# A change to a kernel

A Trainium2 kernel in Tile. Each change is traced through the code before it is run; then its result is given, and at the end why.

## The inputs

From the reference program:

~~~python
kernel_name = 'mk_sandwich_d1_jaxref_r4_da72ca'
_drawn_inputs = setup_inputs
def setup_inputs(seed: int=0):
    np.random.seed(seed)
    _w = jnp.asarray
    def _L0_attn_setup():
        import jax, jax.numpy as jnp
        import numpy as np
        DIM = 256
        DIM_HEAD = 64
        HEADS = DIM // DIM_HEAD
        B, N = (2, 512)
        LN_EPS = 1e-05
        RMS_EPS = 1e-08
        def _rmsnorm(x, gamma):
            d = x.shape[-1]
            norm = jnp.linalg.norm(x, axis=-1, keepdims=True) * d ** (-0.5)
            return x / jnp.maximum(norm, RMS_EPS) * gamma
        def _layernorm(x, gamma, beta):
            mu = jnp.mean(x, axis=-1, keepdims=True)
            var = jnp.var(x, axis=-1, keepdims=True)
            return (x - mu) * jax.lax.rsqrt(var + LN_EPS) * gamma + beta
        key = jax.random.key(seed)
        ks = jax.random.split(key, 8)
        s = DIM ** (-0.5)
        return {'x': jax.random.normal(ks[0], (B, N, DIM), dtype=jnp.float32), 'ln_gamma': jnp.ones((DIM,), jnp.float32), 'ln_beta': jnp.zeros((DIM,), jnp.float32), 'q_gamma': jnp.ones((DIM_HEAD,), jnp.float32), 'k_gamma': jnp.ones((DIM_HEAD,), jnp.float32), 'w_q': jax.random.normal(ks[1], (DIM, DIM), jnp.float32) * s, 'w_k': jax.random.normal(ks[2], (DIM, DIM), jnp.float32) * s, 'w_v': jax.random.normal(ks[3], (DIM, DIM), jnp.float32) * s, 'w_o': jax.random.normal(ks[4], (DIM, DIM), jnp.float32) * s, 'b_o': jnp.zeros((DIM,), jnp.float32)}
    _L0_attn_in = _L0_attn_setup()
    def _L0_ffn_setup():
        import jax, jax.numpy as jnp
        import numpy as np
        B, S, H, E = (2, 2048, 256, 8)
        SCALE = 0.5
        key = jax.random.key(seed)
        k1, k2 = jax.random.split(key)
        x = jax.random.normal(k1, (B, S, H), dtype=jnp.float32)
        gate_w = jax.random.normal(k2, (E, H), dtype=jnp.float32) * 0.02
        coeff = SCALE * (1.0 + 0.05 * jnp.arange(E, dtype=jnp.float32))
        expert_w = coeff[:, None, None] * jnp.eye(H, dtype=jnp.float32)
        return {'x': x, 'gate_w': gate_w, 'expert_w': expert_w}
    _L0_ffn_in = _L0_ffn_setup()
    _d = {'L0_attn_x': _L0_attn_in['x'], 'L0_attn_ln_gamma': _L0_attn_in['ln_gamma'], 'L0_attn_ln_beta': _L0_attn_in['ln_beta'], 'L0_attn_q_gamma': _L0_attn_in['q_gamma'], 'L0_attn_k_gamma': _L0_attn_in['k_gamma'], 'L0_attn_w_q': _L0_attn_in['w_q'], 'L0_attn_w_k': _L0_attn_in['w_k'], 'L0_attn_w_v': _L0_attn_in['w_v'], 'L0_attn_w_o': _L0_attn_in['w_o'], 'L0_attn_b_o': _L0_attn_in['b_o'], 'L0_ffn_gate_w': _L0_ffn_in['gate_w'], 'L0_ffn_expert_w': _L0_ffn_in['expert_w']}
    _x0 = _d['L0_attn_x']
    _d['L0_attn_x'] = jax.random.normal(jax.random.fold_in(jax.random.key(seed), 1), (2, 2048, 256), dtype=_x0.dtype)
    del _x0
    return _d
def setup_inputs(seed=0):
    import zlib
    import numpy as np
    out = dict(_drawn_inputs(seed))
    spreads = {'L0_attn_ln_gamma': (1.0, 0.2),
     'L0_attn_ln_beta': (0.0, 0.1),
     'L0_attn_q_gamma': (1.0, 0.2),
     'L0_attn_k_gamma': (1.0, 0.2),
     'L0_attn_b_o': (0.0, 0.1)}
    factors = {}
    for name, (base, spread) in spreads.items():
        noise = np.random.default_rng([zlib.crc32(name.encode()), seed]).standard_normal(out[name].shape)
        drawn = base * np.exp(spread * noise) if base else spread * noise
        out[name] = jnp.asarray(drawn.astype(out[name].dtype))
    for name, factor in factors.items():
        out[name] = (out[name] * factor).astype(out[name].dtype)
    return out
~~~

## The kernel

This version passes the check below. Parts that the changes do not touch are left out, as marked.

~~~python
from contextlib import ExitStack
import concourse.bass as bass
import concourse.tile as tile
from concourse import mybir
from concourse.masks import make_identity, make_upper_triangular
from concourse._compat import with_exitstack
F32 = mybir.dt.float32
I32 = mybir.dt.int32
U32 = mybir.dt.uint32
AF = mybir.ActivationFunctionType
ALU = mybir.AluOpType
AX = mybir.AxisListType
LN_EPS = 1e-5
RMS_EPS = 1e-8
GAMMA_MAX = 5.0
@with_exitstack
def kernel_body(
    ctx: ExitStack,
    tc: tile.TileContext,
    x: bass.AP,
    ln_gamma: bass.AP,
    ln_beta: bass.AP,
# ... lines 23 to 32 left out
):
    nc = tc.nc
    P = 128
    B, N, D = x.shape
    E = gate_w.shape[0]
    DH = q_gamma.shape[0]
    H = D // DH
    NCH = D // P
    NT = N // P
    NTT = B * NT
    KB = 512
    NKB = N // KB
    QT4 = KB // P
    XG = 4
    HP = P // DH
    const = ctx.enter_context(tc.tile_pool(name="const", bufs=1))
    store = ctx.enter_context(tc.tile_pool(name="store", bufs=1))
    x_f = x.rearrange("b n d -> (b n) d")
    out_f = out.rearrange("b n d -> (b n) d")
    xs = {}
    def load_x(g, pool, tag="xg", bufs=2):
        if pool:
            xs[g] = pool.tile([P, XG, D], F32, tag=tag, name=f"x{g}", bufs=bufs)
        else:
            xs[g] = xs[g - 2]
        nc.sync.dma_start(
            out=xs[g],
            in_=x_f[g * XG * P : (g + 1) * XG * P, :].rearrange("(c p) d -> p c d", p=P),
        )
    def x_tile(t):
        return xs[t // XG][:, t % XG, :]
    gq_all = const.tile([P, DH], F32, tag="gq_all", name="gq_all")
    gk_all = const.tile([P, DH], F32, tag="gk_all", name="gk_all")
# ... lines 66 to 68 left out
    def load_raw(raw, src, name, eng=nc.scalar):
        w = raw.tile([P, NCH, D], F32, tag="wraw", name=name)
        eng.dma_start(out=w, in_=src.rearrange("(c p) i -> p c i", p=P))
        return w
    g_ln = const.tile([P, NCH], F32, tag="g_ln", name="g_ln")
    b_ln = const.tile([P, NCH], F32, tag="b_ln", name="b_ln")
# ... lines 75 to 78 left out
    raw = early.enter_context(tc.tile_pool(name="raw_w", bufs=2))
    wq_raw = load_raw(raw, w_q, "wq_raw")
    wk_raw = load_raw(raw, w_k, "wk_raw")
    ident = const.tile([P, P], F32, tag="ident", name="ident")
    make_identity(nc, ident)
    eps = const.tile([P, 1], F32, tag="eps", name="eps")
    nc.gpsimd.memset(eps, LN_EPS)
    mhalf = const.tile([P, 2 * H], F32, tag="mhalf", name="mhalf")
    nc.gpsimd.memset(mhalf, -0.5)
    ones = const.tile([P, 1], F32, tag="ones", name="ones")
    nc.gpsimd.memset(ones, 1.0)
    eidx = const.tile([P, E], F32, tag="eidx", name="eidx")
    for e in range(E):
        nc.gpsimd.memset(eidx[:, e : e + 1], float(e - E))
    g_q = const.tile([P, 1], F32, tag="g_q", name="g_q")
    g_k = const.tile([P, 1], F32, tag="g_k", name="g_k")
# ... lines 95 to 97 left out
    bo = const.tile([P, D], F32, tag="bo", name="bo")
    nc.gpsimd.dma_start(out=bo, in_=b_o.partition_broadcast(P))
    gate_raw = const.tile([E, D], F32, tag="gate_raw", name="gate_raw")
    nc.gpsimd.dma_start(out=gate_raw, in_=gate_w)
    gqk = const.tile([P, DH], F32, tag="gqk", name="gqk")
    nc.vector.tensor_tensor(gqk, gq_all, gk_all, ALU.mult)
    gqk2 = const.tile([P, DH], F32, tag="gqk2", name="gqk2")
    nc.vector.tensor_tensor(gqk2, gqk, gqk, ALU.mult)
    gmx2 = const.tile([P, 1], F32, tag="gmx2", name="gmx2")
    nc.vector.tensor_reduce(gmx2, gqk2, AX.X, ALU.max)
    bounded = const.tile([P, 1], I32, tag="bounded", name="bounded")
    nc.vector.tensor_scalar(bounded, gmx2, GAMMA_MAX**2, None, ALU.is_le)
    bound = const.tile([P, 1], F32, tag="bound", name="bound")
    nc.scalar.activation(bound, gmx2, AF.Sqrt, scale=float(DH))
    nbound = const.tile([P, 1], F32, tag="nbound", name="nbound")
    nc.vector.tensor_scalar(nbound, bound, -1.0, None, ALU.mult)
    wqkT = const.tile([P, NCH, 2, D], F32, tag="wqkT", name="wqkT")
    wvT = const.tile([P, NCH, D], F32, tag="wvT", name="wvT")
    woT = const.tile([P, NCH, D], F32, tag="woT", name="woT")
    gateT = const.tile([P, NCH, E], F32, tag="gateT", name="gateT")
    def turn_weight(w, pt, dst):
        for ic in range(NCH):
            for oc in range(NCH):
                nc.tensor.transpose(
                    pt[:, ic * NCH + oc, :], w[:, oc, ic * P : (ic + 1) * P], ident
                )
        nc.vector.tensor_copy(dst, pt.rearrange("p (i o) c -> p i (o c)", i=NCH))
    psum_w = early.enter_context(
        tc.tile_pool(name="psum_w", bufs=2, space=bass.MemoryType.PSUM)
    )
    for i, (w, name) in enumerate(((wq_raw, "pt_wq"), (wk_raw, "pt_wk"))):
        pt = psum_w.tile([P, KB // P, P], F32, tag="ps_w", name=name)
        turn_weight(w, pt, wqkT[:, :, i, :])
    early.close()
    def turn_gate(pt):
        for ic in range(NCH):
            nc.tensor.transpose(
                pt[:, ic, :E], gate_raw[:, ic * P : (ic + 1) * P], ident[:E, :E]
            )
        nc.vector.tensor_copy(gateT, pt[:, :NCH, :E])
    def choose(small, pg, t, pick=None):
        top = small.tile([P, 1], F32, tag="top", name=f"top{t}")
        nc.vector.tensor_reduce(top, pg, AX.X, ALU.max)
        tied = small.tile([P, E], F32, tag="tied", name=f"tied{t}")
        nc.vector.scalar_tensor_tensor(tied, pg, top, eidx, ALU.is_equal, ALU.mult)
        first = small.tile([P, 1], F32, tag="first", name=f"first{t}")
        nc.vector.tensor_reduce(first, tied, AX.X, ALU.min)
        if pick is None:
            pick = small.tile([P, E], F32, tag="pick", name=f"pick{t}")
        nc.vector.tensor_scalar(pick, eidx, first, None, ALU.is_equal)
        return pick
    def bounded_path():
        psum = path.enter_context(
            tc.tile_pool(name="psum_b", bufs=1, space=bass.MemoryType.PSUM)
        )
        raw = path.enter_context(tc.tile_pool(name="raw_b", bufs=2))
        wv_raw = load_raw(raw, w_v, "wv_raw", nc.sync)
        wo_raw = load_raw(raw, w_o, "wo_raw", nc.sync)
        small = path.enter_context(tc.tile_pool(name="small_b", bufs=8))
        kv = path.enter_context(tc.tile_pool(name="kv", bufs=2))
# ... lines 158 to 167 left out
        wk = path.enter_context(tc.tile_pool(name="wk", bufs=2))
        route = path.enter_context(tc.tile_pool(name="route", bufs=1))
        dram = path.enter_context(
            tc.tile_pool(name="dram", bufs=1, space=bass.MemoryType.DRAM)
        )
        weTd = dram.tile([E, P, NCH, D], F32, tag="weTd", name="weTd")
        g_q8 = route.tile([P, 1], F32, tag="g_q8", name="g_q8")
        before = route.tile([P, P], F32, tag="before", name="before")
        allones = route.tile([P, P], F32, tag="allones", name="allones")
        col = route.tile([P, P], F32, tag="col", name="col")
        col128 = route.tile([P, NT + E], F32, tag="col128", name="col128")
        token = route.tile([P, NT], F32, tag="token", name="token")
        def four(ps):
            return ps.rearrange("p (a c) -> p a c", c=P)
        def turn_values():
            turn_weight(wv_raw, four(ps_m("pt_wv")), wvT)
            yield
        def turn_rest():
            nc.gpsimd.tensor_scalar(g_q8, g_q, DH**-0.5, None, ALU.mult)
            yield
            turn_weight(wo_raw, four(ps_m("pt_wo")), woT)
            turn_gate(four(ps_m("pt_gate")))
            yield
        def tables():
            make_upper_triangular(nc, before, 1.0, diag=False)
            nc.gpsimd.memset(allones, 1.0)
            for r, step, per_partition in ((col, 1, 0), (col128, P, 0), (token, P, 1)):
                nc.gpsimd.iota(
                    r,
                    [[step, r.shape[-1]]],
                    base=0,
                    channel_multiplier=per_partition,
                    allow_small_or_imprecise_dtypes=True,
                )
            yield
        def ps_m(name):
            return psum.tile([P, KB], F32, tag="ps_m", name=name, bufs=3)
        def ps_s(name):
            return psum.tile([P, HP, KB], F32, tag="ps_s", name=name, bufs=2)
        def rsqrt(dst, src, scale, shift, op):
            n = src.shape[-1]
            t = small.tile([P, 2 * H], F32, tag="rs_t", name="rs_t")
            nc.vector.tensor_scalar(t[:, :n], src, scale, shift, ALU.mult, op)
            nc.gpsimd.tensor_tensor(dst, t[:, :n], mhalf[:, :n], ALU.pow)
        def moments(src, name):
            st = small.tile([P, nc.vector.BN_STATS_DIM], F32, tag="st", name=f"st_{name}")
            nc.vector.bn_stats(st, src)
            mv = small.tile([P, nc.vector.BN_AGGR_DIM], F32, tag="mv", name=f"mv_{name}")
            nc.vector.bn_aggr(mv, st)
            rs = small.tile([P, 1], F32, tag="rs", name=f"rs_{name}")
            return mv, rs
        def norm(src, name, shift=None):
            mv, rs = moments(src, name)
            if shift is None:
                shift = small.tile([P, 1], F32, tag="shift", name=f"shift_{name}")
            if attending:
                rsqrt(rs, mv[:, 1:2], 1.0, LN_EPS, ALU.add)
                nc.gpsimd.tensor_scalar(shift, mv[:, 0:1], rs, -1.0, ALU.mult, ALU.mult)
            else:
                sd = small.tile([P, 1], F32, tag="sd", name=f"sd_{name}")
                nc.scalar.activation(sd, mv[:, 1:2], AF.Sqrt, bias=eps)
                nc.vector.reciprocal(rs, sd)
                nc.vector.tensor_scalar(shift, mv[:, 0:1], rs, -1.0, ALU.mult, ALU.mult)
            return rs, shift
        class Batch:
            def __init__(self, b):
                self.b = b
                self.QT = [None] * NKB
                self.done = set()
                self.KT = kv.tile([P, NCH, N], F32, tag="KT", name=f"KT{b}")
                self.V = kv.tile([P, NT, D], F32, tag="V", name=f"V{b}")
        def project(bt, t):
# ... lines 240 to 244 left out
            xn = wk.tile([P, D], F32, tag="xn", name=f"xn_{n}")
# ... lines 246 to 252 left out
            xnT = wk.tile([P, NCH, P], F32, tag="xnT", name=f"xnT_{n}")
# ... lines 254 to 272 left out
            for c in range(NCH):
                nc.tensor.matmul(
                    pv[:, :D],
                    xnT[:, c, :],
# ... lines 277 to 280 left out
            qk = wk.tile([P, 2 * D], F32, tag="qk", name=f"qk_{n}", bufs=4)
            nc.scalar.copy(qk, pqk)
            nc.scalar.copy(bt.V[:, t, :], pv[:, :D])
            sq = wk.tile([P, 2 * D], F32, tag="sq", name=f"sq_{n}", bufs=1)
            nc.scalar.activation(sq, qk, AF.Square)
            yield
            ss = small.tile([P, 2 * H], F32, tag="ss", name=f"ss_{n}")
# ... lines 288 to 290 left out
            rn = small.tile([P, 2 * H], F32, tag="rn", name=f"rn_{n}")
# ... lines 292 to 294 left out
            nc.vector.tensor_tensor(
                qk3, qk3, rn.unsqueeze(2).to_broadcast([P, 2 * H, DH]), ALU.mult
            )
            yield
            pt = ps_m(f"pt_qk{n}")
            for c in range(2 * NCH):
                nc.tensor.transpose(
                    pt[:, c * P : (c + 1) * P], qk[:, c * P : (c + 1) * P], ident
                )
            cols = bass.ts(t, P)
            qb, j = divmod(t, QT4)
            if bt.QT[qb] is None:
                bt.QT[qb] = kv.tile([P, NCH, KB], F32, tag="QT", name=f"QT{n}", bufs=NKB + 1)
            pt3 = pt.rearrange("p (c n) -> p c n", n=P)
            qt = bt.QT[qb][:, :, bass.ts(j, P)]
            nc.scalar.activation(
                bt.KT[:, :, cols], pt3[:, NCH : 2 * NCH, :], AF.Copy, scale=g_k
            )
            if bt.b == 0:
                nc.vector.tensor_scalar(qt, pt3[:, :NCH, :], g_q8, None, ALU.mult)
            else:
                nc.scalar.activation(qt, pt3[:, :NCH, :], AF.Copy, scale=g_q8)
            bt.done.add(t)
            yield
        def expert_weights(e):
            w = load_raw(raw, expert_w[e], f"we_raw{e}")
            yield
            yield
            wt = raw.tile([P, NCH, D], F32, tag="wraw", name=f"weT{e}")
            turn_weight(w, four(ps_m(f"pt_we{e}")), wt)
            nc.sync.dma_start(out=weTd[e], in_=wt)
            yield
        weD = None
        ring = None
        ring_free = [True] * (NT // NCH)
        def load_experts():
            nonlocal weD, ring
            ring = kv.tile([P, NT, D], F32, tag="V", name="ring")
            weD = kv.tile([P, NCH, E, D], F32, tag="KT", name="weD")
            for e in range(E):
                nc.sync.dma_start(out=weD[:, :, e, :], in_=weTd[e])
            yield
        class Group:
            def __init__(self, name, n):
                self.name, self.T, self.S, self.met = name, n, n + E - 1, 0
                self.picks = route.tile([P, n, E], F32, tag=f"picks{name}", name=f"picks{name}")
                self.pos = route.tile([P, n], U32, tag=f"pos{name}", name=f"pos{name}")
                self.src = route.tile([P, self.S], U32, tag=f"src{name}", name=f"src{name}")
                self.exp = route.tile([P, self.S], I32, tag=f"exp{name}", name=f"exp{name}")
                self.away = route.tile([P, n], F32, tag=f"away{name}", name=f"away{name}")
                rows = dict(x2=n * P, x2n=n * P, fn=self.S * P)
                for k, v in rows.items():
                    setattr(self, k, dram.tile([v, D], F32, tag=k + name, name=k + name))
        def order(gr):
            T, S, n = gr.T, gr.S, gr.name
            ps = ps_m(f"rank{n}")
            picks = gr.picks.rearrange("p t e -> p (t e)")
            nc.tensor.matmul(ps[:, : T * E], before, picks, start=True, stop=True)
            nc.tensor.matmul(ps[:, P : P + T * E], allones, picks, start=True, stop=True)
            rank = ps[:, : T * E].rearrange("p (t e) -> p t e", e=E)
            count = ps[:, P : P + T * E].rearrange("p (t e) -> p t e", e=E)
            def te(name):
                return wk.tile([P, NT, E], F32, tag="te", name=f"{name}{n}", bufs=3)[:, :T, :]
            upto = te("count")
            nc.vector.tensor_copy(upto, count)
            k = 1
            while k < T:
                more = te(f"upto{k}_")
                nc.vector.tensor_copy(more[:, :k, :], upto[:, :k, :])
# ... lines 364 to 368 left out
            over = wk.tile([P, E, NT], F32, tag="over", name=f"over{n}", bufs=1)[:, :, :T]
# ... lines 370 to 375 left out
            tiles = small.tile([P, E], F32, tag="tiles", name=f"tiles{n}")
# ... lines 377 to 379 left out
            while k < E:
                more = small.tile([P, E], F32, tag="tiles", name=f"end{k}_{n}")
# ... lines 382 to 385 left out
            start = small.tile([P, E], F32, tag="start", name=f"start{n}")
# ... lines 387 to 390 left out
            nc.vector.scalar_tensor_tensor(
                w, start.unsqueeze(1).to_broadcast([P, T, E]), float(P), w, ALU.mult, ALU.add
            )
            nc.vector.tensor_tensor(w, w, gr.picks, ALU.mult)
            pos = small.tile([P, NT], F32, tag="pos", name=f"posf{n}", bufs=1)[:, :T]
            nc.vector.tensor_reduce(pos, w, AX.X, ALU.add)
            nc.vector.tensor_copy(gr.pos, pos)
            yield
            sl = wk.tile([P, NT + E, E - 1], F32, tag="over", name=f"sl{n}", bufs=1)[:, :S, :]
# ... lines 400 to 405 left out
            exp = small.tile([P, NT + E], F32, tag="exp", name=f"expf{n}", bufs=1)[:, :S]
            nc.vector.tensor_reduce(exp, sl, AX.X, ALU.add)
            nc.vector.tensor_copy(gr.exp, exp)
            ge = wk.tile([P, NT, NT + E], F32, tag="ge", name=f"ge{n}", bufs=1)[:, :T, : S + 1]
            nc.vector.tensor_tensor(
                ge,
                pos.unsqueeze(2).to_broadcast([P, T, S + 1]),
                col128[:, : S + 1].unsqueeze(1).to_broadcast([P, T, S + 1]),
                ALU.is_ge,
            )
            tile_1 = small.tile([P, NT], F32, tag="t1", name=f"t1{n}", bufs=1)[:, :T]
            nc.vector.tensor_reduce(tile_1, ge, AX.X, ALU.add)
            row = small.tile([P, NT], F32, tag="row", name=f"row{n}", bufs=1)[:, :T]
            nc.vector.tensor_scalar(row, tile_1, -float(P), float(P), ALU.mult, ALU.add)
            nc.vector.tensor_tensor(row, row, pos, ALU.add)
            ids = wk.tile([P, NT, NT + E], F32, tag="ids", name=f"ids{n}", bufs=1)[:, :T, :S]
            nc.vector.tensor_tensor(ids, ge[:, :, :S], ge[:, :, 1:], ALU.subtract)
            nc.vector.tensor_tensor(
                ids, ids, token[:, :T].unsqueeze(2).to_broadcast([P, T, S]), ALU.mult
            )
            inrow = []
            for t in range(0, T, QT4):
                eq = wk.tile([P, 2 * D], F32, tag="qk", name=f"inrow{n}_{t}", bufs=4)
# ... lines 429 to 436 left out
            yield
            ps = ps_m(f"src{n}")
            for t in range(T):
                nc.tensor.matmul(
                    ps[:, :S],
                    inrow[t // QT4][:, t % QT4, :],
# ... lines 443 to 446 left out
            nc.vector.tensor_copy(gr.src, ps[:, :S])
            at = now + 1
            for j in range(S):
                at += 0.5 if at >= len(steps) // PAIR + lead else 1
                queue.append((at, early(places(gr, j))))
            for t in range(T):
                at += 0.5 if at >= len(steps) // PAIR + lead else 1
                queue.append((at + 4, early(collect(gr, t))))
            queue.sort(key=lambda q: q[0])
            yield
        def places(gr, j):
            n = f"{gr.name}{j}"
            xg = wk.tile([P, D], F32, tag="xgath", name=f"xg{n}", bufs=7)
            nc.gpsimd.indirect_dma_start(
                out=xg,
                out_offset=None,
                in_=gr.x2n[:, :],
                in_offset=bass.IndirectOffsetOnAxis(ap=gr.src[:, j : j + 1], axis=0),
                bounds_check=gr.T * P - 1,
                oob_is_err=False,
            )
            e = nc.values_load(
                gr.exp[0:1, j : j + 1],
                engines=[mybir.EngineType.SP],
                min_val=0,
                max_val=E - 1,
            )
            slot = j % (NT // NCH)
            assert ring_free[slot], "a tile of places that still needs its weights"
            ring_free[slot] = False
            w = ring[:, slot * NCH : (slot + 1) * NCH, :]
            nc.sync.dma_start(
                out=w, in_=weTd[bass.ds(e, 1)].rearrange("e p c d -> p (e c) d")
            )
            yield
            if attending:
                yield
            pt = ps_m(f"pt_g{n}")
            for c in range(NCH):
                nc.tensor.transpose(
                    pt[:, c * P : (c + 1) * P], xg[:, c * P : (c + 1) * P], ident
                )
            xT = wk.tile([P, NCH, P], F32, tag="xT", name=f"xT{n}", bufs=5)
            nc.scalar.copy(xT, pt[:, :D].rearrange("p (c n) -> p c n", n=P))
            yield
            pe = ps_m(f"pe{n}")
            for c in range(NCH):
                nc.tensor.matmul(
                    pe[:, :D], xT[:, c, :], w[:, c, :], start=(c == 0), stop=(c == NCH - 1)
                )
            ring_free[slot] = True
            f = wk.tile([P, D], F32, tag="fl", name=f"f{n}", bufs=5)
            nc.vector.tensor_tensor(f, pe[:, :D], xg, ALU.add)
            scale, shift = norm(f, f"f{n}")
            yield
            fn = wk.tile([P, D], F32, tag="fn", name=f"fn{n}")
            nc.scalar.activation(fn, f, AF.Identity, bias=shift, scale=scale)
            nc.sync.dma_start(out=gr.fn[j * P : (j + 1) * P, :], in_=fn)
            yield
        def collect(gr, t):
            n = f"{gr.name}{t}"
            rows = slice(t * P, (t + 1) * P)
            fn = wk.tile([P, D], F32, tag="fg", name=f"fg{n}")
            nc.gpsimd.indirect_dma_start(
                out=fn,
                out_offset=None,
                in_=gr.fn[:, :],
                in_offset=bass.IndirectOffsetOnAxis(ap=gr.pos[:, t : t + 1], axis=0),
                bounds_check=gr.S * P - 1,
                oob_is_err=False,
            )
            x2 = wk.tile([P, D], F32, tag="xr", name=f"x2g{n}")
            nc.sync.dma_start(out=x2, in_=gr.x2[rows, :])
            yield
            yield
            o = wk.tile([P, D], F32, tag="o", name=f"og{n}")
            nc.vector.scalar_tensor_tensor(
                o, x2, gr.away[:, t : t + 1], fn, ALU.add, ALU.add
            )
            tt = gr.first + t
            nc.sync.dma_start(out=out_f[tt * P : (tt + 1) * P, :], in_=o)
            yield
        def tokens(bt, qb, j, oTs, rts, gr):
            tt = bt.b * NT + qb * QT4 + j
            pys = ps_s(f"py{tt}")
            for c in range(NCH):
                for r in range(HP):
                    rows = slice(r * DH, (r + 1) * DH)
                    nc.tensor.matmul(
                        pys[:, r, c * D : (c + 1) * D],
                        oTs[c][rows, bass.ts(j, P)],
                        woT[rows, c, :],
                        start=True,
                        stop=True,
                    )
            y = bo
            for c in range(NCH):
                for r in range(HP):
                    z = wk.tile([P, D], F32, tag="y", name=f"y{tt}_{c}_{r}", bufs=3)
                    nc.vector.scalar_tensor_tensor(
# ... lines 547 to 549 left out
                        y,
                        ALU.mult,
                        ALU.add,
                    )
                    y = z
            xr = wk.tile([P, D], F32, tag="xr", name=f"xr{tt}")
            nc.sync.dma_start(out=xr, in_=x_f[tt * P : (tt + 1) * P, :])
            if gr:
                away = gr.away[:, tt - gr.first : tt - gr.first + 1]
            else:
                away = small.tile([P, 1], F32, tag="away", name=f"away{tt}")
            scale, _ = norm(y, f"z{tt}", away)
            yield
            x2 = wk.tile([P, D], F32, tag="x2", name=f"x2_{tt}", bufs=4)
            nc.vector.scalar_tensor_tensor(x2, y, scale, xr, ALU.mult, ALU.add)
            scale, shift = norm(x2, f"y{tt}")
            yield
            x2n = wk.tile([P, D], F32, tag="x2n", name=f"x2n{tt}", bufs=3)
            nc.scalar.activation(x2n, x2, AF.Identity, bias=shift, scale=scale)
            if gr:
                rows = slice((tt - gr.first) * P, (tt - gr.first + 1) * P)
                nc.sync.dma_start(out=gr.x2[rows, :], in_=x2)
                nc.sync.dma_start(out=gr.x2n[rows, :], in_=x2n)
            yield
            pt = ps_m(f"pt_f{tt}")
            for c in range(NCH):
                nc.tensor.transpose(
                    pt[:, c * P : (c + 1) * P], x2n[:, c * P : (c + 1) * P], ident
                )
            xT = wk.tile([P, NCH, P], F32, tag="xT", name=f"xT{tt}", bufs=5)
            nc.scalar.copy(xT, pt[:, :D].rearrange("p (c n) -> p c n", n=P))
            yield
            pg = ps_m(f"pg{tt}")
            for c in range(NCH):
                nc.tensor.matmul(
                    pg[:, :E],
                    xT[:, c, :],
                    gateT[:, c, :],
                    start=(c == 0),
                    stop=(c == NCH - 1),
                )
            pick = choose(small, pg[:, :E], tt, gr and gr.picks[:, tt - gr.first, :])
            yield
            if gr:
# ... lines 594 to 598 left out
            f = x2n
            EB = KB // D
            for g in range(E // EB):
                pe = ps_m(f"pe{tt}_{g}")
                for c in range(NCH):
                    nc.tensor.matmul(
                        pe,
                        xT[:, c, :],
                        weD[:, c, g * EB : (g + 1) * EB, :].rearrange("p e d -> p (e d)"),
                        start=(c == 0),
                        stop=(c == NCH - 1),
                    )
                for i in range(EB):
                    e = g * EB + i
                    tag = ("f", 2) if e < E - 1 else ("fl", 5)
                    z = wk.tile([P, D], F32, tag=tag[0], name=f"f{tt}_{e}", bufs=tag[1])
                    nc.vector.scalar_tensor_tensor(
                        z,
                        pe[:, i * D : (i + 1) * D],
                        pick[:, e : e + 1],
                        f,
                        ALU.mult,
                        ALU.add,
                    )
                    f = z
            scale, shift = norm(f, f"f{tt}")
            both = small.tile([P, 1], F32, tag="both", name=f"both{tt}")
            nc.gpsimd.tensor_tensor(both, shift, away, ALU.add)
            yield
            o = wk.tile([P, D], F32, tag="o", name=f"o{tt}")
            nc.vector.scalar_tensor_tensor(o, f, scale, x2, ALU.mult, ALU.add)
            nc.vector.tensor_scalar(o, o, both, None, ALU.add)
            nc.sync.dma_start(out=out_f[tt * P : (tt + 1) * P, :], in_=o)
            yield
        queue, running = [], []
        def early(g):
            firsts.add(g)
            return g
        firsts, begun = set(), {}
        def between(now):
            new = []
            while queue and queue[0][0] <= now:
                new.append(queue.pop(0)[1])
                if new[-1] in firsts:
                    next(new[-1])
            old = running[:]
            running.extend(new)
            due = old + [g for g in new if g not in firsts]
            begun.update((g, now) for g in new)
            if now < NT + 4:
# ... lines 649 to 653 left out
        for t in range(NT):
            queue.append((t, project(batches[0], t)))
        steps = [
            (b, qb, c, kc)
            for b in range(B)
            for qb in range(NKB)
            for c in range(NCH)
            for kc in range(NT)
        ]
        groups = []
        for name, first, n in (("A", 0, NT), ("B", NT, NT - QT4)):
            groups.append(Group(name, n))
            groups[-1].first = first
        queue.append((NT + NT * NKB + 4, load_experts()))
        queue.append((2, turn_values()))
        queue.append((3, turn_rest()))
        queue.append((NT + 4, tables()))
        PAIR = 2
        def fetch(g):
            load_x(g, None)
            yield
        def projected(t):
            return NT + 4 + 3 * t
        for t in range(NT):
            queue.append((projected(t), project(batches[1], t)))
        for g in range(2, NTT // XG):
            last = (g - 1) * XG - 1
            queue.append((last + 1 if last < NT else projected(last - NT) + 1, fetch(g)))
        for e in range(E):
            queue.append((NT + 2 * e, expert_weights(e)))
        queue.sort(key=lambda q: q[0])
        def ready(i):
            b, qb, c, kc = steps[i]
            return batches[b].done.issuperset({kc, *range(qb * QT4, (qb + 1) * QT4)})
        def scores(i):
            b, qb, c, kc = steps[i]
            bt = batches[b]
            s = ps_s(f"s{i}")
            for r in range(HP):
                rows = slice(r * DH, (r + 1) * DH)
                nc.tensor.matmul(
                    s[:, r, :],
                    bt.KT[rows, c, bass.ts(kc, P)],
                    bt.QT[qb][rows, c, :],
                    start=True,
                    stop=True,
                )
            p = wk.tile([P, HP, KB], F32, tag="p", name=f"p{i}", bufs=5)
            nc.scalar.activation(p, s, AF.Exp, bias=nbound)
            return p
        def block_sums(i, acc, rt):
            sm = ps_m(f"sm{i}")
            for r in range(HP):
                for j in range(QT4):
# ... lines 708 to 713 left out
                    )
            nc.vector.reciprocal(rt, sm[:, : HP * QT4])
            yield
        def add(i, p):
            nonlocal acc, first
            kc = steps[i][3]
            if kc == 0:
                first = p
            elif kc == 1:
                acc = wk.tile([P, HP, KB], F32, tag="acc", name=f"acc{i}", bufs=2)
                nc.vector.tensor_tensor(acc, first, p, ALU.add)
            else:
                nc.vector.tensor_tensor(acc, acc, p, ALU.add)
        def weigh(i, p):
            nonlocal po
            b, qb, c, kc = steps[i]
            if kc == 0:
                po = psum.tile([P, KB], F32, tag="ps_o", name=f"po{i}", bufs=1)
            for r in range(HP):
                h = c * HP + r
                nc.tensor.matmul(
                    po[r * DH : (r + 1) * DH, :],
                    batches[b].V[:, kc, h * DH : (h + 1) * DH],
# ... lines 737 to 739 left out
                )
        po = acc = first = None
        oTs, rts = [], []
        attending = True
        now = lead = 0
        while not all(ready(i) for i in range(PAIR)):
            between(now)
            now += 1
        held = [scores(i) for i in range(PAIR)]
        for g in range(len(steps) // PAIR):
            mine = range(g * PAIR, (g + 1) * PAIR)
            then = [i + PAIR for i in mine if i + PAIR < len(steps)]
            while not all(ready(i) for i in then):
                between(now)
                now += 1
            lead = now - g
            ahead = [scores(i) for i in then]
            for i, p in zip(mine, held):
                add(i, p)
# ... lines 759 to 762 left out
            held = ahead
            b, qb, c, kc = steps[mine[-1]]
            if kc == NT - 1:
                oT = wk.tile([P, KB], F32, tag="oT", name=f"oT{g}", bufs=4)
                nc.scalar.copy(oT, po)
                rt = small.tile([P, HP * QT4], F32, tag="rt", name=f"rt{g}")
# ... lines 769 to 771 left out
                if c == NCH - 1:
                    tt = b * NT + qb * QT4
                    gr = next((g for g in groups if g.first <= tt < g.first + g.T), None)
                    last = gr and tt + QT4 == gr.first + gr.T
                    gap = 2 if last else 4 if then else 1
                    for j in range(QT4):
                        queue.append(
                            (now + 1 + gap * j, tokens(batches[b], qb, j, oTs, rts, gr))
                        )
                    oTs, rts = [], []
                queue.sort(key=lambda q: q[0])
        attending = False
        while queue or running:
            between(now)
            now += 1
    def general_path():
        psum = path.enter_context(
            tc.tile_pool(name="psum_g", bufs=1, space=bass.MemoryType.PSUM)
        )
        raw = path.enter_context(tc.tile_pool(name="raw_g", bufs=2))
        small = path.enter_context(tc.tile_pool(name="small_g", bufs=4))
        gst = path.enter_context(tc.tile_pool(name="gst", bufs=1))
        weT = gst.tile([P, NCH, E, D], F32, tag="weT", name="weT")
# ... lines 795 to 797 left out
        def ps_s(name):
            return psum.tile([P, KB], F32, tag="ps_s", name=name, bufs=5)
        def ps_t(name):
            return psum.tile([P, KB // P, P], F32, tag="ps_t", name=name, bufs=2)
        def ps_o(name):
            return psum.tile([P, DH], F32, tag="ps_o", name=name, bufs=1)
# ... lines 804 to 806 left out
        def norm_scalars(src, name):
            st = small.tile([P, nc.vector.BN_STATS_DIM], F32, tag="st", name=f"st_{name}")
            nc.vector.bn_stats(st, src)
            mv = small.tile([P, nc.vector.BN_AGGR_DIM], F32, tag="mv", name=f"mv_{name}")
            nc.vector.bn_aggr(mv, st)
            sd = small.tile([P, 1], F32, tag="sd", name=f"sd_{name}")
            nc.scalar.activation(sd, mv[:, 1:2], AF.Sqrt, bias=eps)
            rs = small.tile([P, 1], F32, tag="rsd", name=f"rsd_{name}")
            nc.vector.reciprocal(rs, sd)
            return mv[:, 0:1], rs
        def layernorm(dst, src, name):
            mean, rs = norm_scalars(src, name)
            nc.vector.tensor_scalar(dst, src, mean, rs, ALU.subtract, ALU.mult)
        ys = [gst.tile([P, D], F32, tag=f"y{t}", name=f"y{t}") for t in range(NTT)]
        with ExitStack() as attn_ctx:
            kv = attn_ctx.enter_context(tc.tile_pool(name="kv", bufs=1))
            wk = attn_ctx.enter_context(tc.tile_pool(name="wk", bufs=2))
            def project(b):
                QT = kv.tile([P, NCH, N], F32, tag="QT", name=f"QT{b}")
                KT = kv.tile([P, NCH, N], F32, tag="KT", name=f"KT{b}")
                V = kv.tile([P, NT, D], F32, tag="V", name=f"V{b}")
                xns, qkns = {}, {}
                def norms(t):
                    n = f"{b}_{t}"
                    x1 = wk.tile([P, D], F32, tag="x1", name=f"x1_{n}")
                    layernorm(x1, x_tile(b * NT + t), f"a{n}")
                    xn = wk.tile([P, D], F32, tag="xn", name=f"xn_{n}")
                    layernorm(xn, x1, f"b{n}")
                    xns[t] = xn
                def products(t):
                    n = f"{b}_{t}"
                    xn = xns.pop(t)
                    pt = ps_t(f"pt_x{n}")
                    for c in range(NCH):
                        nc.tensor.transpose(pt[:, c, :], xn[:, c * P : (c + 1) * P], ident)
                    xnT = wk.tile([P, NCH, P], F32, tag="xnT", name=f"xnT_{n}")
                    for c in range(NCH):
# ... lines 844 to 869 left out
                    sq = wk.tile([P, 2 * D], F32, tag="sq", name=f"sq_{n}", bufs=1)
                    nc.scalar.activation(sq, pqk, AF.Square)
                    ss = small.tile([P, 2 * H], F32, tag="ss", name=f"ss_{n}")
# ... lines 873 to 875 left out
                    sc = small.tile([P, 2 * H], F32, tag="sc", name=f"sc_{n}")
# ... lines 877 to 879 left out
                    nr = small.tile([P, 2 * H], F32, tag="nr", name=f"nr_{n}")
                    nc.scalar.activation(nr, sc, AF.Sqrt)
                    rn = small.tile([P, 2 * H], F32, tag="rn", name=f"rn_{n}")
                    nc.vector.reciprocal(rn, nr)
                    qkn = wk.tile([P, 2 * D], F32, tag="qkn", name=f"qkn_{n}")
# ... lines 885 to 919 left out
            def attend(b, QT, KT, V):
                osbs = {}
                def scores(qt, h):
# ... lines 923 to 926 left out
                    mx4 = small.tile([P, NKB], F32, tag="mx4", name=f"mx4_{n}")
# ... lines 928 to 938 left out
                    nmx = small.tile([P, 1], F32, tag="nmx", name=f"nmx_{n}")
                    nc.vector.tensor_reduce(nmx, mx4, AX.X, ALU.max, negate=True)
                    p = wk.tile([P, N], F32, tag="p", name=f"p_{n}")
                    sum4 = small.tile([P, NKB], F32, tag="sum4", name=f"sum4_{n}")
# ... lines 943 to 951 left out
                def values(qt, h, p, sum4):
                    n = f"{b}_{qt}_{h}"
                    G = KB // P
                    pT = wk.tile([P, NT, P], F32, tag="pT", name=f"pT_{n}", bufs=1)
                    po = ps_o(f"po{n}")
                    def weigh(g):
                        for j in range(G):
                            kc = g * G + j
                            nc.tensor.matmul(
                                po,
                                pT[:, kc, :],
                                V[:, kc, h * DH : (h + 1) * DH],
                                start=(kc == 0),
                                stop=(kc == NT - 1),
                            )
# ... lines 967 to 977 left out
                    tot = small.tile([P, 1], F32, tag="tot", name=f"tot_{n}")
                    nc.vector.tensor_reduce(tot, sum4, AX.X, ALU.add)
                    rt = small.tile([P, 1], F32, tag="rt", name=f"rt_{n}")
                    nc.vector.reciprocal(rt, tot)
                    if h == 0:
                        osbs[qt] = wk.tile([P, D], F32, tag="osb", name=f"osb_{b}_{qt}")
# ... lines 984 to 986 left out
                def project_out(qt):
# ... lines 988 to 992 left out
                    oT = wk.tile([P, NCH, P], F32, tag="oT", name=f"oT_{n}")
# ... lines 994 to 1015 left out
        ffn = path.enter_context(tc.tile_pool(name="ffn", bufs=3))
        x2s, x2ns, banks, picks, fs = {}, {}, {}, {}, {}
        def residual(t):
            zn = ffn.tile([P, D], F32, tag="zn", name=f"zn{t}")
            layernorm(zn, ys[t], f"z{t}")
            x2 = ffn.tile([P, D], F32, tag="x2", name=f"x2_{t}", bufs=5)
            nc.gpsimd.tensor_tensor(x2, x_tile(t), zn, ALU.add)
            x2n = ffn.tile([P, D], F32, tag="x2n", name=f"x2n{t}")
            layernorm(x2n, x2, f"y{t}")
            x2s[t], x2ns[t] = x2, x2n
        def experts(t):
# ... lines 1027 to 1029 left out
            xT = ffn.tile([P, NCH, P], F32, tag="xT", name=f"xT{t}")
# ... lines 1031 to 1037 left out
            EB = KB // D
# ... lines 1039 to 1050 left out
        def combine(t):
            f = x2ns.pop(t)
            pick = picks.pop(t)
            EB = KB // D
            for e in range(E):
                g = ffn.tile([P, D], F32, tag="f", name=f"f{t}_{e}", bufs=4)
# ... lines 1057 to 1067 left out
        def finish(t):
            fn = ffn.tile([P, D], F32, tag="fn", name=f"fn{t}")
            layernorm(fn, fs.pop(t), f"f{t}")
            o = ffn.tile([P, D], F32, tag="o", name=f"o{t}")
            nc.gpsimd.tensor_tensor(o, x2s.pop(t), fn, ALU.add)
            nc.sync.dma_start(out=out_f[t * P : (t + 1) * P, :], in_=o)
# ... lines 1074 to 1087 left out
_INS = [
# ... lines 1089 to 1101 left out
_OUTS = [((2, 2048, 256), "float32")]
def kernel(**inputs):
# ... lines 1104 to 1110 left out
    for name in _INS:
        a = _np.ascontiguousarray(inputs[name])
        arrays[f"in_{name}_dram"] = a
        args.append(nc.dram_tensor(f"in_{name}_dram", a.shape, _mybir.dt.from_np(a.dtype), kind="ExternalInput").ap())
    for i, (shape, dtype) in enumerate(_OUTS):
        dt = _mybir.dt.from_np(_np.dtype(dtype))
        args.append(nc.dram_tensor(f"out_{i}_dram", shape, dt, kind="ExternalOutput").ap())
# ... lines 1118 to 1123 left out
~~~

## The check

Each version is built for the chip and then run in the instruction-level simulator with its race detector on. The run must end, and the outputs must be finite and agree with the reference within bounds. A version can fail by a data race, a semaphore race, a deadlock, NaN or inf, wrong values, a read of memory that it has not written, or a refusal by the build. The simulator fills memory that was never written with NaN and refuses most reads of bytes that still belong to an earlier tile. Tile gives a tile its slot at its first write; tiles of one tag take their slots in the order in which the code first writes them, while other ready work may be reordered; a deadlock over slots is found when the kernel is built.

## Change 1, to the kernel above

~~~diff
--- before.py
+++ after.py
@@ -337,6 +337,7 @@
         class Group:
             def __init__(self, name, n):
                 self.name, self.T, self.S, self.met = name, n, n + E - 1, 0
+                self.left = self.S
                 self.picks = route.tile([P, n, E], F32, tag=f"picks{name}", name=f"picks{name}")
                 self.pos = route.tile([P, n], U32, tag=f"pos{name}", name=f"pos{name}")
                 self.src = route.tile([P, self.S], U32, tag=f"src{name}", name=f"src{name}")
@@ -449,8 +450,8 @@
             for j in range(S):
                 at += 0.5 if at >= len(steps) // PAIR + lead else 1
                 queue.append((at, early(places(gr, j))))
-            for t in range(T):
-                at += 0.5 if at >= len(steps) // PAIR + lead else 1
+            for t in range(0, T, 2):
+                at += 1 if at >= len(steps) // PAIR + lead else 2
                 queue.append((at + 4, early(collect(gr, t))))
             queue.sort(key=lambda q: q[0])
             yield
@@ -486,7 +487,7 @@
                 nc.tensor.transpose(
                     pt[:, c * P : (c + 1) * P], xg[:, c * P : (c + 1) * P], ident
                 )
-            xT = wk.tile([P, NCH, P], F32, tag="xT", name=f"xT{n}", bufs=5)
+            xT = wk.tile([P, NCH, P], F32, tag="xT", name=f"xT{n}", bufs=4)
             nc.scalar.copy(xT, pt[:, :D].rearrange("p (c n) -> p c n", n=P))
             yield
             pe = ps_m(f"pe{n}")
@@ -495,36 +496,40 @@
                     pe[:, :D], xT[:, c, :], w[:, c, :], start=(c == 0), stop=(c == NCH - 1)
                 )
             ring_free[slot] = True
-            f = wk.tile([P, D], F32, tag="fl", name=f"f{n}", bufs=5)
+            gr.left -= 1
+            f = wk.tile([P, D], F32, tag="fl", name=f"f{n}", bufs=6)
             nc.vector.tensor_tensor(f, pe[:, :D], xg, ALU.add)
             scale, shift = norm(f, f"f{n}")
             yield
-            fn = wk.tile([P, D], F32, tag="fn", name=f"fn{n}")
-            nc.scalar.activation(fn, f, AF.Identity, bias=shift, scale=scale)
-            nc.sync.dma_start(out=gr.fn[j * P : (j + 1) * P, :], in_=fn)
+            nc.scalar.activation(f, f, AF.Identity, bias=shift, scale=scale)
+            nc.sync.dma_start(out=gr.fn[j * P : (j + 1) * P, :], in_=f)
             yield
         def collect(gr, t):
             n = f"{gr.name}{t}"
-            rows = slice(t * P, (t + 1) * P)
-            fn = wk.tile([P, D], F32, tag="fg", name=f"fg{n}")
-            nc.gpsimd.indirect_dma_start(
-                out=fn,
-                out_offset=None,
-                in_=gr.fn[:, :],
-                in_offset=bass.IndirectOffsetOnAxis(ap=gr.pos[:, t : t + 1], axis=0),
-                bounds_check=gr.S * P - 1,
-                oob_is_err=False,
-            )
-            x2 = wk.tile([P, D], F32, tag="xr", name=f"x2g{n}")
-            nc.sync.dma_start(out=x2, in_=gr.x2[rows, :])
-            yield
-            yield
-            o = wk.tile([P, D], F32, tag="o", name=f"og{n}")
-            nc.vector.scalar_tensor_tensor(
-                o, x2, gr.away[:, t : t + 1], fn, ALU.add, ALU.add
-            )
-            tt = gr.first + t
-            nc.sync.dma_start(out=out_f[tt * P : (tt + 1) * P, :], in_=o)
+            z = kv.tile([P, NCH, KB], F32, tag="QT", name=f"fg{n}", bufs=NKB + 1)
+            for i in range(2):
+                nc.gpsimd.indirect_dma_start(
+                    out=z[:, i, :D],
+                    out_offset=None,
+                    in_=gr.fn[:, :],
+                    in_offset=bass.IndirectOffsetOnAxis(
+                        ap=gr.pos[:, t + i : t + i + 1], axis=0
+                    ),
+                    bounds_check=gr.S * P - 1,
+                    oob_is_err=False,
+                )
+                nc.sync.dma_start(
+                    out=z[:, i, D:], in_=gr.x2[(t + i) * P : (t + i + 1) * P, :]
+                )
+            yield
+            yield
+            for i in range(2):
+                o = z[:, i, :D]
+                nc.vector.scalar_tensor_tensor(
+                    o, z[:, i, D:], gr.away[:, t + i : t + i + 1], o, ALU.add, ALU.add
+                )
+                tt = gr.first + t + i
+                nc.sync.dma_start(out=out_f[tt * P : (tt + 1) * P, :], in_=o)
             yield
         def tokens(bt, qb, j, oTs, rts, gr):
             tt = bt.b * NT + qb * QT4 + j
@@ -564,7 +569,11 @@
             nc.vector.scalar_tensor_tensor(x2, y, scale, xr, ALU.mult, ALU.add)
             scale, shift = norm(x2, f"y{tt}")
             yield
-            x2n = wk.tile([P, D], F32, tag="x2n", name=f"x2n{tt}", bufs=3)
+            if gr:
+                x2n = wk.tile([P, D], F32, tag="x2n", name=f"x2n{tt}")
+            else:
+                kept = wk.tile([P, HP, KB], F32, tag="p", name=f"kept{tt}", bufs=5)
+                x2n, last = kept[:, 0, :D], kept[:, 0, D:]
             nc.scalar.activation(x2n, x2, AF.Identity, bias=shift, scale=scale)
             if gr:
                 rows = slice((tt - gr.first) * P, (tt - gr.first + 1) * P)
@@ -576,7 +585,10 @@
                 nc.tensor.transpose(
                     pt[:, c * P : (c + 1) * P], x2n[:, c * P : (c + 1) * P], ident
                 )
-            xT = wk.tile([P, NCH, P], F32, tag="xT", name=f"xT{tt}", bufs=5)
+            if gr:
+                xT = wk.tile([P, NCH, P], F32, tag="xT", name=f"xT{tt}", bufs=4)
+            else:
+                xT = kept[:, 1, :D].rearrange("p (c n) -> p c n", n=P)
             nc.scalar.copy(xT, pt[:, :D].rearrange("p (c n) -> p c n", n=P))
             yield
             pg = ps_m(f"pg{tt}")
@@ -596,39 +608,41 @@
                     queue.append((now, order(gr)))
                     queue.sort(key=lambda q: q[0])
                 return
+            while any(gr.left for gr in groups):
+                yield
             f = x2n
             EB = KB // D
-            for g in range(E // EB):
-                pe = ps_m(f"pe{tt}_{g}")
-                for c in range(NCH):
-                    nc.tensor.matmul(
-                        pe,
-                        xT[:, c, :],
-                        weD[:, c, g * EB : (g + 1) * EB, :].rearrange("p e d -> p (e d)"),
-                        start=(c == 0),
-                        stop=(c == NCH - 1),
-                    )
-                for i in range(EB):
-                    e = g * EB + i
-                    tag = ("f", 2) if e < E - 1 else ("fl", 5)
-                    z = wk.tile([P, D], F32, tag=tag[0], name=f"f{tt}_{e}", bufs=tag[1])
-                    nc.vector.scalar_tensor_tensor(
-                        z,
-                        pe[:, i * D : (i + 1) * D],
-                        pick[:, e : e + 1],
-                        f,
-                        ALU.mult,
-                        ALU.add,
-                    )
-                    f = z
+            for e in range(E):
+                if e % (HP * EB) == 0:
+                    if e:
+                        yield
+                    pes = ps_s(f"pe{tt}_{e}").rearrange("p r (e d) -> p r e d", d=D)
+                    for r in range(HP):
+                        for c in range(NCH):
+                            nc.tensor.matmul(
+                                pes[:, r].rearrange("p e d -> p (e d)"),
+                                xT[:, c, :],
+                                weD[:, c, e + r * EB : e + (r + 1) * EB, :].rearrange(
+                                    "p e d -> p (e d)"
+                                ),
+                                start=(c == 0),
+                                stop=(c == NCH - 1),
+                            )
+                z = last
+                if e < E - 1:
+                    z = wk.tile([P, D], F32, tag="f", name=f"f{tt}_{e}")
+                nc.vector.scalar_tensor_tensor(
+                    z, pes[:, e // EB % HP, e % EB, :], pick[:, e : e + 1], f, ALU.mult, ALU.add
+                )
+                f = z
             scale, shift = norm(f, f"f{tt}")
             both = small.tile([P, 1], F32, tag="both", name=f"both{tt}")
             nc.gpsimd.tensor_tensor(both, shift, away, ALU.add)
             yield
-            o = wk.tile([P, D], F32, tag="o", name=f"o{tt}")
-            nc.vector.scalar_tensor_tensor(o, f, scale, x2, ALU.mult, ALU.add)
-            nc.vector.tensor_scalar(o, o, both, None, ALU.add)
-            nc.sync.dma_start(out=out_f[tt * P : (tt + 1) * P, :], in_=o)
+            nc.scalar.activation(f, f, AF.Identity, bias=both, scale=scale)
+            yield
+            nc.vector.tensor_tensor(f, f, x2, ALU.add)
+            nc.sync.dma_start(out=out_f[tt * P : (tt + 1) * P, :], in_=f)
             yield
         queue, running = [], []
         def early(g):
@@ -773,7 +787,7 @@
                     tt = b * NT + qb * QT4
                     gr = next((g for g in groups if g.first <= tt < g.first + g.T), None)
                     last = gr and tt + QT4 == gr.first + gr.T
-                    gap = 2 if last else 4 if then else 1
+                    gap = 1 if last else 4 if then else 1
                     for j in range(QT4):
                         queue.append(
                             (now + 1 + gap * j, tokens(batches[b], qb, j, oTs, rts, gr))
~~~

### Trace

1. The diff, hunk by hunk.
 - `Group.__init__`: a Python counter `self.left = self.S`.
 - `order`: `collect` is queued for even `t` only, spaced 2 (or 1 late).
 - `places`: tag `xT` goes from 5 to 4 bufs. `gr.left -= 1` follows the matmuls. Tag `fl` goes to 6 bufs, and the normalised row is written in place of `f`, so tag `fn` goes.
 - `collect`: one [P, 2, 512] tile of `kv` tag `QT` (5 bufs) carries two token tiles.
 - `tokens`, `x2n`: 2 bufs with a group, else a third of a `p` tile (`kept`, 5 bufs), which also gives `last` and `xT`.
 - `tokens`, expert part: a wait on `gr.left`, PSUM from `ps_s` (2 bufs of 2 banks) instead of `ps_m`, a `yield` between the two halves of the experts, tag `f` for experts 0 to 6, and `last` for expert 7.
 - `tokens`, end: a ScalarE Identity and a VectorE add, both in place.
 - `gap`: 2 becomes 1 for the last tokens of a group.

2. Constants: D=256, NCH=2, KB=512, HP=2, E=8, NT=16, QT4=4, NKB=4, PAIR=2. There are 2·4·2·16=256 steps, so 128 trips of the main loop. Group A has T=16, S=23. Group B has T=12, S=19. Tiles 28 to 31 have `gr` None.

3. `collect`: are all `fn` rows traced as written before the gather? A place starting at step s while attending skips at s+1, transposes at s+2, multiplies at s+3 and stores at s+4. The first collect is at least 1+4=5 steps after the last place, and its first part runs at its own start. The store at s+4 precedes s+5, so the DRAM dependency is recorded. Both T are even, so `t + i` ends at 15 and 11, inside `gr.pos` and `gr.away`. Closed.

4. `collect`: can the `QT` slots run out? Eight query tiles come first in five slots. Group A's collects come around trip 100, when batch 0's four are finished, and batch 1's first is done after trip 80. One collect lives about three steps with starts two apart, so two live tiles suffice. Each half `z[:, i, :D]` and `z[:, i, D:]` is filled by a DMA before the VectorE read, and the output overlays input `o` exactly. Closed.

5. `places`: `nc.scalar.activation(f, f, ...)` is exactly in place, and the store reads `f` afterwards under the tile's dependencies. Six slots of `fl` now serve places only. Closed.

6. `kept`: four tiles of `p` are first written after the last `scores`, since these tokens are queued only at the end of the last block. Five slots hold four. Contents: `kept[:, 0, :D]` is x2n, `kept[:, 0, D:]` is `last`, `kept[:, 1, :D]` is xT, which are disjoint. `last` and `kept` are local to `tokens` and used only where `gr` is None, since the group branch returns. Closed.

7. `x2n` at 2 bufs with a gap of 1: token j transposes in the step in which token j+1 writes, and j stands earlier in `running`. Two slots do. Closed.

8. PSUM indices: `pes` is [P, 2, 2, 256]. For e=0, r=0 takes experts 0-1 and r=1 takes 2-3; for e=4, 4-5 and 6-7. The reader uses `e // EB % HP`: 0,0,1,1,0,0,1,1. Each matmul writes 512 fp32, which is one 2 KiB bank, the limit that the Trainium skill's PSUM page gives. Values and banks agree.

9. The wait: `while any(gr.left for gr in groups): yield`. Does it end? `left` falls once per place, and places do not depend on these four tokens in program generation. It ends. When does it end relative to the four tokens? Take lead as zero.
 - Group B's last tokens are queued around trip 111; the last starts near 115 and reaches its group branch about five steps later, then `order` takes about three steps. Places start near 125: about four at one per step, then fifteen at half a step, so the last starts near 136 and multiplies about two steps later, near 138.
 - Tiles 28 to 31 start near 128 to 131. Their yields follow the first norm, x2, x2n, xT and pick, so the loop is reached near 133 to 136.
 So all four stand in the wait loop when `left` reaches zero. Part of `order` and `between` is left out, so a step or two may shift, but two tokens waiting together is enough for what follows.

10. Now the release. In one step every waiting token resumes, in list order. Token 28 runs e=0,1,2,3 and stops at
 `if e: yield` with e=4. Then token 29 runs e=0..3, then 30, then 31. Only in the following step does token 28 run e=4.

11. Tag `f`: `z = wk.tile([P, D], F32, tag="f", name=f"f{tt}_{e}")`, with the pool's `bufs=2`. First-write order is therefore f28_0, f28_1, f28_2, f28_3, f29_0, f29_1, f29_2, f29_3, ..., f31_3, f28_4, ... By hand:
 - f28_0 slot 0, f28_1 slot 1. f28_0 is read by the write of f28_1, then free.
 - f28_2 slot 0, f28_3 slot 1. f28_2 is then free.
 - f29_0 takes slot 0. f28_3 is still live: its reader is token 28's e=4 instruction, which takes `f` as an input.
 - f29_1 needs a slot. Slot 0 holds f29_0, whose reader is the instruction that writes f29_1 itself. Slot 1 holds f28_3, whose reader writes f28_4.

12. Question: can f28_4's instruction run ahead and free slot 1? f28_4 is a tile of the same tag, first written after f29_1 in code order, and tiles of one tag get their slots in that order. It also needs a slot of its own, and both are taken. So f29_1 waits for f28_4's instruction, and that waits behind f29_1. The cycle closes and no other work holds a slot of `f` to release. The replaced code had no yield inside the expert chain, so a chain's last intermediate was always read before the next token's first was written, and two slots sufficed.

13. Could staggered tokens escape? If token 29 resumed one step after token 28, token 28's e=4..6 would come before f29_0 in the list. But step 9 shows the wait gathering the tokens, which removes the stagger that starts one step apart would give.

14. Remaining places, briefly. Final ops: `both` is a [P,1] bias and `scale` a [P,1] scale; the product plus shift plus away, then plus x2, equals the old formula. `x2` has 4 slots for 4 held tokens, `pick` and `away` 8. The `ps_s` tiles have two slots, each read within its own half. No fault there.

15. Weighing: values, DRAM order and PSUM banks hold. The two slots of `f` with a yield between f_3 and f_4 of tokens released together give a circular wait over slots, met while the kernel is scheduled, before any simulation. The forecast is a slot deadlock at build time.

Verdict before the run: it deadlocks (chance of passing: 5 in 100).

### Result

The version deadlocked.

~~~text
DeadlockException: Deadlock detected!
Tile f29_1_7512 (needed by I-7513, InstTensorScalarPtr from kernel.py::634) is waiting for a slot of tag 'f' of pool 'wk' (bufs=2); all of that tag's slots are held by f28_3_7503, f29_0_7510.
Tile pe31_0_7531 (needed by I-7532, InstMatmult from kernel.py::622) is waiting for a slot of tag 'ps_s' of pool 'psum_b' (bufs=2); all of that tag's slots are held by pe29_0_7505, pe30_0_7518.
If the tiles on a line above must be live at the same time, raise bufs= for their tag or give some of them another tag.
  line 1132, in kernel: with _tile.TileContext(nc) as tc:
~~~

## Trying a fix

Step 12 found it: `f29_1` needs a slot while `f28_3` and `f29_0` hold both of tag `f`. The `ps_s` line follows: `pe29_0` and `pe30_0` await the same stalled chains. Expert 3's result must cross the yield outside `f`; the token's idle `last` can carry it.

~~~diff
--- before.py
+++ after.py
@@ -630,5 +630,5 @@
                             )
                 z = last
-                if e < E - 1:
+                if (e + 1) % (HP * EB):
                     z = wk.tile([P, D], F32, tag="f", name=f"f{tt}_{e}")
                 nc.vector.scalar_tensor_tensor(
~~~

Experts 3 and 7 now write `last`, so no `f` tile outlives its half: `f_2` and `f_6` are read before the yield or the end, and two slots suffice. Expert 4 reads `last` before expert 7 overwrites it, its input then being `f_6`. No space is added. The `ps_s` halves drain in order. A second fault hidden by this one, in `QT` or `p` slots, is the remaining risk; the counts there leave room, so passing is likely. Chance of passing: 90 in 100.

The patched version passed the check.

The run confirms that the build no longer finds a cycle and that the outputs agree, in the check alone and not on a chip. The patch cures the fault and adds no slot. The `yield` between the halves stays, and no part of the change is given up. Deleting `if e:` with its `yield` was another place to mend; no run tested it.

## Why change 1 failed

By the slot terms printed with the check, tiles of one tag get their slots in code order of first write; a slot is free again only after its tile's last use. A tile held over a `yield` therefore keeps its slot while other tokens' first writes go ahead of its reader.

On a chip. The build stops while the instructions are being ordered, so no program exists and nothing reaches a chip.

The trace in hindsight. Steps 10 to 12 decided it.

Two side statements are false. Step 1, "else a third of a `p` tile": x2n is 256 of 1024 columns, a quarter. Step 4, "starts two apart, so two live tiles suffice": late collects start one apart (`at += 1`), so three or more can be live at once, still within the five slots once attention is over.

Step 9 rested on partly hidden `order` and `between` and on a lead taken as zero; the result settles that tokens 28 and 29 stood together at the release. Step 14's finding for `ps_s` holds, and the patched version passed with those lines as they were.

To carry over. When a yield is put inside a chain of rotating tiles and several such chains can interleave there, as after a common wait, list the tag's first writes across the chains and check which tile each chain holds over the yield against `bufs`.
